# A change to a kernel

A Trainium2 kernel in raw Bass. Each change is traced through the code before it is run; then its result is given, and at the end why.

## The inputs

From the reference program:

~~~python
kernel_name = 'mk_conv_attn_hybrid_d2_conv_nchw512_r4_4478a4'
~~~

The reference program's inputs, by name, type and shape:

~~~text
x: float32 [2, 128, 16, 16]
L0_conv_log_A: float32 [16]
L0_conv_dt_w: float32 [16]
L0_conv_dt_b: float32 []
L0_conv_ln_w: float32 [16, 16]
L0_conv_ln_b: float32 [16, 16]
L1_attn_w_qkv: float32 [384, 128]
L1_attn_w_out: float32 [128, 128]
L1_attn_b_out: float32 [128]
~~~

## The kernel

This version passes the check below.

~~~python
import math
from contextlib import ExitStack
import concourse.bass as bass
from concourse import mybir
F32 = mybir.dt.float32
F16 = mybir.dt.float16
BF16 = mybir.dt.bfloat16
U32 = mybir.dt.uint32
ALU = mybir.AluOpType
ACT = mybir.ActivationFunctionType
AX_X = mybir.AxisListType.X
P = 128
B, C, HW = 2, 128, 256
D = 16
HALVES = HW // P
NT = B * HALVES
ROWS = P // D
GROUP = C // 32
HEADS, HD = 8, 16
PAIRS = HEADS // 2
HG = 4
NG = B * HEADS // HG
VW = 32
EPS = 1e-5
DECAY = -math.log(0.9)
LO, SA, OUT_LO, SHL, SHR = 16, 24, 32, 39, 40
WIN = 4
HOT_N = SHR + 1 - LO
LN_EXP_SET = 6
WARM_Z, WARM_SCAN = 3, 9
SHIFTS_BEFORE_SUMS, SUMS_BEFORE_SHIFTS = (2, 3, 4, 4), (0, 0, 1, 2)
SHIFT_UNIT = 256.0
def conv_attn_ffn(nc, x, log_A, dt_w, dt_b, ln_w, ln_b, w_qkv, w_out, b_out, out):
    with ExitStack() as ctx:
        def sb(name, shape, dt=F32):
            return ctx.enter_context(nc.sbuf_tensor(name, shape, dt))
        def sem(name):
            return ctx.enter_context(nc.semaphore(name))
        x_sb = sb("x_sb", [P, B, HW])
        wqkv_sb = sb("wqkv_sb", [P, 3, P])
        wout_sb = sb("wout_sb", [P, P])
        wout_pad = sb("wout_pad", [P, 2, HG, VW])
        params = sb("params", [5, P])
        loga_bc = sb("loga_bc", [P, D])
        dtb_bc = sb("dtb_bc", [P, 1])
        bout_bc = sb("bout_bc", [P, P])
        wT = sb("wT", [P, 3, P])
        woutT = sb("woutT", [P, 2, P])
        pcol = sb("pcol", [P, 5])
        dtw_blocks = sb("dtw_blocks", [P, ROWS])
        exp_loga = sb("exp_loga", [P, D])
        ident = sb("ident", [P, P])
        ident16 = sb("ident16", [P, P], F16)
        group_avg = sb("group_avg", [P, P])
        row_mask = sb("row_mask", [P, ROWS])
        qmk = sb("qmk", [P, HW], F16)
        ones_v = sb("ones_v", [P, VW])
        win_w = sb("win_w", [P, D])
        iota_i = sb("iota_i", [P, D])
        cst = sb("cst", [P, B, 6])
        cmv = sb("cmv", [P, B, 3])
        gmv = sb("gmv", [P, B, 3])
        negvar = sb("negvar", [P, B])
        rs_in = sb("rs_in", [P, 2, B])
        rs_ln = sb("rs_ln", [P, 2, B])
        rs = sb("rs", [P, 2, B])
        one_s = sb("one_s", [P, B])
        neg_ms = sb("neg_ms", [P, B])
        xh = sb("xh", [P, B, HW])
        y0 = sb("y0", [P, B, HW])
        xn = sb("xn", [P, NT, C])
        sp_abs = sb("sp_abs", [P, NT * ROWS])
        sp_exp = sb("sp_exp", [P, NT * ROWS])
        sp_ln = sb("sp_ln", [P, NT * ROWS])
        sp_relu = sb("sp_relu", [P, NT * ROWS])
        sp_sum = sb("sp_sum", [P, NT * ROWS])
        sp_a = sb("sp_a", [P, NT * ROWS])
        decay = sb("decay", [P, B, D, D])
        hs = sb("hs", [P, NT, C])
        t1 = sb("t1", [P, NT, C])
        t1b = sb("t1b", [P, NT, C])
        tst = sb("tst", [P, NT, 6])
        tmv = sb("tmv", [P, NT, 2])
        tln = sb("tln", [P, NT])
        trs = sb("trs", [P, NT])
        xt = sb("xt", [P, NT, C])
        xtT = sb("xtT", [P, NT * P])
        q_parts = sb("q_parts", [P, NT, HEADS, 2, 2, HD], F16)
        k_parts = sb("k_parts", [P, NT, HEADS, 2, 2, HD], F16)
        qT = sb("qT", [P, HEADS, NT * P], F16)
        kT = sb("kT", [P, HEADS, NT * P], F16)
        v_aug = sb("v_aug", [P, NT, HEADS, VW])
        negmax = sb("negmax", [P, NG, HG, HALVES])
        mparts = sb("mparts", [P, NG, HALVES, HG, VW], F16)
        probs = sb("probs", [P, B * HEADS, HALVES, HW])
        rsum = sb("rsum", [P, NG, HW])
        oT = sb("oT", [P, NG, HW])
        t2 = sb("t2", [P, NT, C])
        fst = sb("fst", [P, NT, 6])
        fmv = sb("fmv", [P, NT, 2])
        fln = sb("fln", [P, NT])
        frs = sb("frs", [P, NT])
        xf = sb("xf", [P, NT, C])
        t3 = sb("t3", [P, NT, C])
        cold = sb("cold", [P, NT, HOT_N])
        mark = sb("mark", [P, NT])
        is_shl = sb("is_shl", [P, NT])
        sgn = sb("sgn", [P, NT])
        either = sb("either", [P, NT])
        off = sb("off", [P, NT])
        cand = sb("cand", [P, NT, 3, D])
        first = sb("first", [P, NT, 3])
        idx = sb("idx", [P, NT, 3], U32)
        val = sb("val", [P, NT], U32)
        amt0 = sb("amt0", [P, NT])
        amt = sb("amt", [P, NT], U32)
        shifted = sb("shifted", [P, NT], U32)
        nib = sb("nib", [P, NT, 2], U32)
        nib_on = sb("nib_on", [P, NT, 2])
        eq = sb("eq", [P, NT, 2, D])
        warm = sb("warm", [P, 512], BF16)
        y_sb = sb("y_sb", [P, B, HW])
        ps = ctx.enter_context(nc.psum_tensor("ps", [P, 8, 512], F32))
        xhT_ps, y0T_ps, aT_ps = ps[:, 0:2, 0:HW], ps[:, 2:4, 0:HW], ps[:, 4:6, 0:HW]
        w_ps = ps[:, 6, :]
        g_ps = ps[:, 7, 0:6].rearrange("p (b k) -> p b k", k=3)
        pcol_ps = ps[:, 5, 0:5]
        z_ps = ps[:, 7, 32:32 + NT * ROWS]
        xtT_ps = ps[:, 0:2, 0:HW]
        qkv_ps = ps[:, 2:6, :]
        qT_ps = [ps[:, 0, :].bitcast(F16), ps[:, 6, :].bitcast(F16)]
        kT_ps = [ps[:, 1, :].bitcast(F16), ps[:, 7, :].bitcast(F16)]
        s1_ps = [ps[:, 0, :], ps[:, 1, :]]
        s2_ps = [ps[:, 2:4, :], ps[:, 4:6, :]]
        woutT_ps = ps[:, 6, 0:2 * P]
        mT_ps = ps[:, 7, 0:HW // 2].bitcast(F16)
        pv_ps, sum_ps = ps[:, 6, 0:HW], ps[:, 7, HW:2 * HW]
        proj_ps, y_ps = ps[:, 0:2, 0:HW], ps[:, 4:6, 0:HW]
        s_x = [sem(f"x{b}_in") for b in range(B)]
        s_wqkv, s_wout, s_params, s_bc = sem("wqkv_in"), sem("wout_in"), sem("params_in"), sem("bc_in")
        s_ident, s_gavg, s_consts, s_pad = sem("ident"), sem("gavg"), sem("consts"), sem("pads")
        s_pool = sem("pool_step")
        s_dve = sem("dve_step")
        s_act = sem("act_step")
        s_gst, s_gps, s_rsin, s_rs = sem("gstats"), sem("gavg_done"), sem("rs_in"), sem("rs_ready")
        s_y0c, s_xh, s_y0 = sem("y0_coefs"), sem("xh_ready"), sem("y0_ready")
        s_xhT, s_y0T, s_pcolT, s_wTp = sem("xhT_done"), sem("y0T_done"), sem("pcolT_done"), sem("wT_done")
        s_pcol, s_dtw, s_wT, s_ela = sem("pcol_ready"), sem("dtw_ready"), sem("wT_ready"), sem("expA_ready")
        s_xnv, s_xna, s_z = sem("xn_dve"), sem("xn_act"), sem("z_done")
        s_warm = sem("warm_ready")
        s_scan, s_tst = sem("scan_done"), sem("tstats_ready")
        s_abs = sem("abs_ready")
        s_spl, s_spa, s_dec, s_aT = sem("softplus_ln"), sem("softplus_a"), sem("decay_ready"), sem("aT_done")
        s_t1, s_tmv, s_trs, s_xt = sem("t1_ready"), sem("tvar_ready"), sem("trs_ready"), sem("xt_ready")
        s_xtTp, s_xtT, s_qkv = sem("xtT_done"), sem("xtT_ready"), sem("qkv_done")
        s_hi, s_v, s_lo = sem("hi_ready"), sem("v_ready"), sem("lo_ready")
        s_qTp, s_kTp, s_even, s_odd = sem("qT_done"), sem("kT_done"), sem("even_stacks"), sem("odd_stacks")
        s_s1, s_max, s_mp, s_mT = sem("s1_done"), sem("max_ready"), sem("mparts_ready"), sem("mT_done")
        s_mre, s_mro = sem("even_shifts"), sem("odd_shifts")
        s_s2, s_exp, s_pv, s_oT = sem("s2_done"), sem("exp_done"), sem("pv_done"), sem("oT_ready")
        s_sum, s_rsum = sem("sums_done"), sem("rsum_ready")
        s_wpad, s_wo, s_woT = sem("wout_padded"), sem("woutT_done"), sem("woutT_ready")
        s_proj, s_t2 = sem("proj_done"), sem("t2_ready")
        s_t1b, s_fmv, s_frs, s_t3 = sem("t1b_ready"), sem("fvar_ready"), sem("frs_ready"), sem("t3_ready")
        s_yT, s_y0s, s_y1, s_out = sem("yT_done"), sem("y0s_ready"), sem("y1s_ready"), sem("out_done")
        block = ctx.enter_context(nc.Block())
        def twice(v):
            return v.rearrange("p (h d) -> p h d", d=HD).unsqueeze(2).broadcast_to([P, HEADS, 2, HD])
        def tiles(b):
            return range(HALVES * b, HALVES * (b + 1))
        @block.sync
        def _(sp):
            xv = x.rearrange("b c h w -> c b (h w)")
            for b in range(B):
                sp.dma_start(x_sb[:, b, :], xv[:, b, :]).then_inc(s_x[b], 16)
            sp.dma_start(wqkv_sb[:], w_qkv.rearrange("(k p) h -> p k h", p=P)).then_inc(s_wqkv, 16)
            sp.dma_start(wout_sb[:], w_out).then_inc(s_wout, 16)
            yv = out.rearrange("b c h w -> c b (h w)")
            for b in range(B):
                sp.wait_ge((s_y0s, s_y1)[b], 1)
                sp.dma_start(yv[:, b, :], y_sb[:, b, :]).then_inc(s_out, 16)
            sp.wait_ge(s_out, 16 * B)
        @block.gpsimd
        def _(pool):
            given = {}
            def link(ins, s=s_pool):
                given[s] = given.get(s, 0) + 1
                ins.then_inc(s, 1)
                pool.wait_ge(s, given[s])
            link(pool.memset(ident[:], 0.0))
            link(pool.memset(group_avg[:], 1.0 / GROUP))
            link(pool.memset(row_mask[:], 1.0))
            link(pool.affine_select(out=ident[:], in_=ident[:], compare_op=ALU.not_equal, fill=1.0, base=0,
                               pattern=[[-1, P]], channel_multiplier=1), s_ident)
            gv = group_avg[:].rearrange("p (g i) -> p g i", i=GROUP)
            link(pool.affine_select(out=gv, in_=gv, compare_op=ALU.is_ge, fill=0.0, base=0,
                                    pattern=[[-GROUP, P // GROUP], [0, GROUP]], channel_multiplier=1))
            link(pool.affine_select(out=gv, in_=gv, compare_op=ALU.is_ge, fill=0.0, base=GROUP - 1,
                               pattern=[[GROUP, P // GROUP], [0, GROUP]], channel_multiplier=-1), s_gavg)
            link(pool.affine_select(out=row_mask[:], in_=row_mask[:], compare_op=ALU.is_ge, fill=0.0, base=0,
                                    pattern=[[-D, ROWS]], channel_multiplier=1))
            link(pool.affine_select(out=row_mask[:], in_=row_mask[:], compare_op=ALU.is_ge, fill=0.0, base=D - 1,
                               pattern=[[D, ROWS]], channel_multiplier=-1), s_gavg)
            pool.wait_ge(s_ident, 1)
            link(pool.tensor_copy(ident16[:], ident[:]), s_consts)
            qv, kv = (m[:].rearrange("p (g a e) t -> p g a e t", a=2, e=2) for m in (qT, kT))
            for e in range(2):
                free = slice(P // 2 * (1 - e), P // 2 * (2 - e))
                link(pool.memset(kT[:].rearrange("p (a e) t -> p a e t", e=2)[free, :, e, :], 0.0))
                for a in range(2):
                    row = P // 2 * (1 - e) + VW * a
                    link(pool.memset(kv[row:row + 2, :, a, e, :], SHIFT_UNIT), s_pad)
                link(pool.memset(qT[:].rearrange("p (a e) t -> p a e t", e=2)[free, :, e, :], 0.0), s_pad)
            link(pool.memset(v_aug[:], 0.0), s_pad)
            link(pool.memset(mparts[:], 0.0), s_pad)
            link(pool.iota(qmk[:], pattern=[[1, HW]], base=0, channel_multiplier=-1,
                           allow_small_or_imprecise_dtypes=True))
            link(pool.tensor_scalar(qmk[:], qmk[:], 0.0, 0.0, ALU.max, ALU.add), s_consts)
            link(pool.memset(wout_pad[:], 0.0))
            pool.wait_ge(s_wout, 16)
            pool.tensor_copy(wout_pad[:].rearrange("p g j w -> p (g j) w")[:, :, 0:HD],
                             wout_sb[:].rearrange("p (h d) -> p h d", d=HD)).then_inc(s_wpad, 1)
            link(pool.memset(ones_v[:], 1.0), s_consts)
            link(pool.iota(iota_i[:], pattern=[[1, D]], base=0, channel_multiplier=0,
                      allow_small_or_imprecise_dtypes=True), s_consts)
            link(pool.iota(win_w[:], pattern=[[1, D]], base=1 << 23, channel_multiplier=0,
                      allow_small_or_imprecise_dtypes=True), s_consts)
            pool.wait_ge(s_bc, 48)
            for b in range(B):
                pool.wait_ge(s_t1, b + 1)
                for t in tiles(b):
                    pool.tensor_tensor(t1b[:, t, :], t1[:, t, :], bout_bc[:], ALU.add).then_inc(s_t1b, 1)
        @block.scalar
        def _(act):
            act.add_instruction(mybir.InstLoadActFuncSet(name=nc.get_next_instruction_name(),
                                                         act_func_set_id=LN_EXP_SET, ins=[], outs=[]))
            lw = ln_w.rearrange("(t a) d -> t (a d)", t=HALVES)
            lb = ln_b.rearrange("(t a) d -> t (a d)", t=HALVES)
            act.dma_start(params[0:2, :], lw).then_inc(s_params, 16)
            act.dma_start(params[2:4, :], lb).then_inc(s_params, 16)
            act.dma_start(params[4:5, :].rearrange("p (r d) -> p r d", d=D),
                          dt_w.rearrange("(a r d) -> a r d", a=1, r=1).broadcast_to([1, ROWS, D])).then_inc(s_params, 16)
            act.dma_start(loga_bc[:], log_A.rearrange("(a d) -> a d", a=1).broadcast_to([P, D])).then_inc(s_bc, 16)
            act.dma_start(dtb_bc[:], dt_b.broadcast_to([P, 1])).then_inc(s_bc, 16)
            act.dma_start(bout_bc[:], b_out.rearrange("(a d) -> a d", a=1).broadcast_to([P, P])).then_inc(s_bc, 16)
            steps = [0]
            def link(ins):
                steps[0] += 1
                ins.then_inc(s_act, 1)
                act.wait_ge(s_act, steps[0])
            act.wait_ge(s_rsin, 1)
            link(act.activation(rs_ln[:], rs_in[:], ACT.Ln))
            act.activation(rs[:], rs_ln[:], ACT.Exp, scale=-0.5).then_inc(s_rs, 1)
            act.wait_ge(s_y0c, 2)
            def y0_part(b):
                act.activation(y0[:, b, :], x_sb[:, b, :], ACT.Identity, bias=neg_ms[:, b:b + 1],
                               scale=one_s[:, b:b + 1]).then_inc(s_y0, 1)
            y0_part(0)
            act.wait_ge(s_pcol, 1)
            act.wait_ge(s_xhT, 2)
            for h in range(HALVES):
                act.activation(xn[:, HALVES + h, :], xhT_ps[:, 1, P * h:P * (h + 1)], ACT.Identity,
                               bias=pcol[:, 2 + h:3 + h], scale=pcol[:, h:h + 1]).then_inc(s_xna, 1)
            y0_part(1)
            act.wait_ge(s_bc, 48)
            act.activation(exp_loga[:], loga_bc[:], ACT.Exp).then_inc(s_ela, 1)
            act.wait_ge(s_z, 1)
            act.activation(sp_abs[:], z_ps, ACT.Abs, bias=dtb_bc[:]).then_inc(s_abs, 1)
            act.wait_ge(s_abs, 1)
            link(act.activation(sp_exp[:], sp_abs[:], ACT.Exp, scale=-1.0))
            act.activation(sp_ln[:], sp_exp[:], ACT.Ln, bias=1.0).then_inc(s_spl, 1)
            for b in range(B):
                act.wait_ge(s_spa, b + 1)
                act.activation(decay[:, b, :, :], sp_a[:, D * b:D * (b + 1)].unsqueeze(2).broadcast_to([P, D, D]),
                               ACT.Exp, scale=-1.0).then_inc(s_dec, 1)
            act.wait_ge(s_wTp, 1)
            act.mul(wT[:, 0, :], w_ps[:, 0:P], 1.0 / (math.sqrt(HD) * DECAY)).then_inc(s_wT, 1)
            act.copy(wT[:, 1:3, :], w_ps[:, P:3 * P].rearrange("p (k h) -> p k h", k=2)).then_inc(s_wT, 1)
            for b in range(B):
                act.wait_ge(s_tmv, 2 * b + 2)
                link(act.activation(tln[:, 2 * b:2 * b + 2], tmv[:, 2 * b:2 * b + 2, 1], ACT.Ln, bias=EPS))
                act.activation(trs[:, 2 * b:2 * b + 2], tln[:, 2 * b:2 * b + 2], ACT.Exp, scale=-0.5)\
                   .then_inc(s_trs, 1)
            def high_parts(t):
                act.wait_ge(s_qkv, t + 1)
                act.copy(q_parts[:, t, :, 0, :, :], twice(qkv_ps[:, t, 0:P])).then_inc(s_hi, 1)
                act.copy(k_parts[:, t, :, :, 0, :], twice(qkv_ps[:, t, P:2 * P])).then_inc(s_hi, 1)
            def v_part(t):
                act.wait_ge(s_lo, 2 * t + 2)
                if t == 0:
                    act.wait_ge(s_pad, 7)
                act.copy(v_aug[:, t, :, 0:HD],
                         qkv_ps[:, t, 2 * P:3 * P].rearrange("p (h d) -> p h d", d=HD)).then_inc(s_v, 1)
            def even_stacks(b):
                for src, dst, s_done in ((qT_ps, qT, s_qTp), (kT_ps, kT, s_kTp)):
                    act.wait_ge(s_done, b + 1)
                    act.copy(dst[:].rearrange("p (a e) t -> p a e t", e=2)[0:P // 2, :, 0, HW * b:HW * (b + 1)],
                             src[b][0:P // 2, :].rearrange("p (a t) -> p a t", a=PAIRS)).then_inc(s_even, 1)
            def even_shifts(g):
                act.wait_ge(s_mT, g + 1)
                act.copy(qT[:].rearrange("p (a e) t -> p a e t", e=2)[P // 2:P, 2 * (g % 2):2 * (g % 2) + 2, 0,
                                                                      HW * (g // 2):HW * (g // 2 + 1)],
                         mT_ps[P // 2:P, :].unsqueeze(1).broadcast_to([P // 2, 2, HW])).then_inc(s_mre, 1)
            for t in range(NT - 1):
                high_parts(t)
            v_part(0)
            v_part(1)
            even_stacks(0)
            high_parts(NT - 1)
            v_part(2)
            v_part(3)
            act.wait_ge(s_wo, 1)
            act.copy(woutT[:].rearrange("p g c -> p (g c)"), woutT_ps).then_inc(s_woT, 1)
            even_stacks(1)
            def token_scale(b):
                act.wait_ge(s_fmv, 2 * b + 2)
                link(act.activation(fln[:, 2 * b:2 * b + 2], fmv[:, 2 * b:2 * b + 2, 1], ACT.Ln, bias=EPS))
                act.activation(frs[:, 2 * b:2 * b + 2], fln[:, 2 * b:2 * b + 2], ACT.Exp, scale=-0.5)\
                   .then_inc(s_frs, 1)
            for c in range(B * HEADS // 2):
                if c % 2 == 0:
                    even_shifts(c // 2)
                act.wait_ge(s_s2, c + 1)
                act.activation(probs[:, 2 * c:2 * c + 2, :, :].rearrange("p h k q -> p (h k q)"),
                               s2_ps[c % 2].rearrange("p a n -> p (a n)"), ACT.Exp, scale=DECAY)\
                   .then_inc(s_exp, 1)
            token_scale(0)
            token_scale(1)
            act.wait_ge(s_yT, B)
            act.copy(y_sb[:, 1, :], y_ps[:, 1, :]).then_inc(s_y1, 1)
        @block.vector
        def _(dve):
            steps = [0]
            def link(*many):
                for ins in many:
                    steps[0] += 1
                    ins.then_inc(s_dve, 1)
                dve.wait_ge(s_dve, steps[0])
            dve.memset(warm[:], 0.0).then_inc(s_warm, 1)
            for b in range(B):
                dve.wait_ge(s_x[b], 16)
                link(dve.bn_stats(cst[:, b, :], x_sb[:, b, :]))
            link(*[dve.bn_aggr(cmv[:, b, 0:2], cst[:, b, :]) for b in range(B)])
            for b in range(B):
                dve.scalar_tensor_tensor(cmv[:, b, 2:3], cmv[:, b, 0:1], cmv[:, b, 0:1], cmv[:, b, 1:2],
                                         ALU.mult, ALU.add).then_inc(s_gst, 1)
            dve.wait_ge(s_gps, 1)
            link(dve.tensor_copy(gmv[:], g_ps))
            link(*[dve.scalar_tensor_tensor(negvar[:, b:b + 1], gmv[:, b, 0:1], gmv[:, b, 0:1], gmv[:, b, 2:3],
                                            ALU.mult, ALU.subtract) for b in range(B)])
            link(dve.tensor_scalar(rs_in[:, 0, :], negvar[:], -1.0, EPS, ALU.mult, ALU.add))
            dve.scalar_tensor_tensor(rs_in[:, 1, :], rs_in[:, 0, :], EPS, cmv[:, :, 1], ALU.mult, ALU.add)\
               .then_inc(s_rsin, 1)
            dve.wait_ge(s_pcolT, 1)
            dve.tensor_copy(pcol[:], pcol_ps).then_inc(s_pcol, 1)
            dve.wait_ge(s_pcol, 1)
            dve.wait_ge(s_gavg, 2)
            dve.tensor_scalar(dtw_blocks[:], row_mask[:], pcol[:, 4:5], None, ALU.mult).then_inc(s_dtw, 1)
            dve.wait_ge(s_rs, 1)
            for b in range(B):
                dve.tensor_scalar(xh[:, b, :], x_sb[:, b, :], cmv[:, b, 0:1], rs[:, 1, b:b + 1],
                                  ALU.subtract, ALU.mult).then_inc(s_xh, 1)
                if b == 0:
                    dve.tensor_scalar(one_s[:], rs[:, 0, :], 1.0, None, ALU.add).then_inc(s_y0c, 1)
                    dve.scalar_tensor_tensor(neg_ms[:], gmv[:, :, 0], -1.0, rs[:, 0, :], ALU.mult, ALU.mult)\
                       .then_inc(s_y0c, 1)
            dve.wait_ge(s_xhT, 1)
            for h in range(HALVES):
                dve.tensor_scalar(xn[:, h, :], xhT_ps[:, 0, P * h:P * (h + 1)], pcol[:, h:h + 1], pcol[:, 2 + h:3 + h],
                                  ALU.mult, ALU.add).then_inc(s_xnv, 1)
            dve.wait_ge(s_abs, 1)
            dve.wait_ge(s_bc, 48)
            link(dve.tensor_scalar(sp_relu[:], z_ps, dtb_bc[:], 0.0, ALU.add, ALU.max))
            dve.wait_ge(s_spl, 1)
            link(dve.tensor_tensor(sp_sum[:], sp_relu[:], sp_ln[:], ALU.add))
            dve.wait_ge(s_ela, 1)
            for b in range(B):
                dve.tensor_tensor(sp_a[:, D * b:D * (b + 1)], sp_sum[:, D * b:D * (b + 1)], exp_loga[:], ALU.mult)\
                   .then_inc(s_spa, 1)
            for b in range(B):
                dve.wait_ge(s_aT, b + 1)
                if b == 0:
                    dve.wait_ge(s_xnv, 2)
                else:
                    dve.wait_ge(s_xna, 2)
                for t in tiles(b):
                    dve.tensor_tensor_scan(hs[:, t, :], aT_ps[:, b, P * (t % 2):P * (t % 2 + 1)], xn[:, t, :], 0.0,
                                           ALU.mult, ALU.add).then_inc(s_scan, 1)
            for b in range(B):
                dve.wait_ge(s_y0T, b + 1)
                dve.wait_ge(s_scan, 2 * b + 2)
                dve.tensor_tensor(t1[:, 2 * b:2 * b + 2, :], y0T_ps[:, b, :].rearrange("p (t c) -> p t c", c=C),
                                  hs[:, 2 * b:2 * b + 2, :], ALU.add).then_inc(s_t1, 1)
            for t in range(NT):
                dve.wait_ge(s_t1, t // 2 + 1)
                dve.bn_stats(tst[:, t, :], t1[:, t, :]).then_inc(s_tst, 1)
                if t % 2 == 1:
                    for u in (t - 1, t):
                        dve.wait_ge(s_tst, u + 1)
                        dve.bn_aggr(tmv[:, u, :], tst[:, u, :]).then_inc(s_tmv, 1)
            for t in range(NT):
                dve.wait_ge(s_trs, t // 2 + 1)
                dve.wait_ge(s_tmv, t + 1)
                dve.tensor_scalar(xt[:, t, :], t1[:, t, :], tmv[:, t, 0:1], trs[:, t:t + 1],
                                  ALU.subtract, ALU.mult).then_inc(s_xt, 1)
            for b in range(B):
                dve.wait_ge(s_xtTp, b + 1)
                dve.tensor_copy(xtT[:, HW * b:HW * (b + 1)], xtT_ps[:, b, :]).then_inc(s_xtT, 1)
            def low_parts(t):
                dve.wait_ge(s_hi, 2 * t + 2)
                dve.tensor_tensor(q_parts[:, t, :, 1, :, :], twice(qkv_ps[:, t, 0:P]), q_parts[:, t, :, 0, :, :],
                                  ALU.subtract).then_inc(s_lo, 1)
                dve.tensor_tensor(k_parts[:, t, :, :, 1, :], twice(qkv_ps[:, t, P:2 * P]), k_parts[:, t, :, :, 0, :],
                                  ALU.subtract).then_inc(s_lo, 1)
            def odd_stacks(b):
                for src, dst, s_done in ((qT_ps, qT, s_qTp), (kT_ps, kT, s_kTp)):
                    dve.wait_ge(s_done, b + 1)
                    dve.tensor_copy(dst[:].rearrange("p (a e) t -> p a e t", e=2)[P // 2:P, :, 1, HW * b:HW * (b + 1)],
                                    src[b][P // 2:P, :].rearrange("p (a t) -> p a t", a=PAIRS)).then_inc(s_odd, 1)
            def odd_shifts(g):
                dve.wait_ge(s_mT, g + 1)
                dve.tensor_copy(qT[:].rearrange("p (a e) t -> p a e t", e=2)[0:P // 2, 2 * (g % 2):2 * (g % 2) + 2, 1,
                                                                             HW * (g // 2):HW * (g // 2 + 1)],
                                mT_ps[0:P // 2, :].unsqueeze(1).broadcast_to([P // 2, 2, HW])).then_inc(s_mro, 1)
            def invert(g):
                dve.wait_ge(s_sum, g + 1)
                dve.reciprocal(rsum[:, g, :], sum_ps).then_inc(s_rsum, 1)
            def normalise(g):
                dve.wait_ge(s_rsum, g + 1)
                dve.wait_ge(s_pv, g + 1)
                dve.tensor_tensor(oT[:, g, :], pv_ps, rsum[:, g, :], ALU.mult).then_inc(s_oT, 1)
            def residual(b):
                dve.wait_ge(s_proj, b + 1)
                dve.wait_ge(s_t1b, 2 * b + 2)
                dve.tensor_tensor(t2[:, 2 * b:2 * b + 2, :], proj_ps[:, b, :].rearrange("p (t c) -> p t c", c=C),
                                  t1b[:, 2 * b:2 * b + 2, :], ALU.add).then_inc(s_t2, 1)
                dve.wait_ge(s_t2, b + 1)
                link(*[dve.bn_stats(fst[:, t, :], t2[:, t, :]) for t in tiles(b)])
                for t in tiles(b):
                    dve.bn_aggr(fmv[:, t, :], fst[:, t, :]).then_inc(s_fmv, 1)
            def token_norm(b):
                dve.wait_ge(s_frs, b + 1)
                dve.wait_ge(s_fmv, 2 * b + 2)
                link(*[dve.tensor_scalar(xf[:, t, :], t2[:, t, :], fmv[:, t, 0:1], frs[:, t:t + 1],
                                         ALU.subtract, ALU.mult) for t in tiles(b)])
            def table():
                link(dve.tensor_scalar(cold[:], xf[:, :, LO:LO + HOT_N], 0.5, 16.0, ALU.is_le, ALU.mult),
                     dve.tensor_scalar(mark[:], xf[:, :, 0], 0.5, None, ALU.is_gt),
                     dve.tensor_scalar(is_shl[:], xf[:, :, SHL], 0.5, None, ALU.is_gt),
                     dve.tensor_scalar(either[:], xf[:, :, SHR], 0.5, None, ALU.is_gt))
                for k in range(3):
                    dve.tensor_tensor(cand[:, :, k, :], cold[:, :, WIN * k:WIN * k + D],
                                      win_w[:].unsqueeze(1).broadcast_to([P, NT, D]), ALU.add).then_inc(s_dve, 1)
                steps[0] += 3
                link(dve.tensor_tensor(either[:], is_shl[:], either[:], ALU.max))
                link(dve.tensor_reduce(first[:], cand[:], AX_X, ALU.min),
                     dve.tensor_tensor(either[:], either[:], mark[:], ALU.mult),
                     dve.tensor_scalar(sgn[:], is_shl[:], 2.0, -1.0, ALU.mult, ALU.add))
                link(dve.tensor_scalar(idx[:], first[:].bitcast(U32), 15, None, ALU.bitwise_and))
                link(dve.tensor_tensor(amt0[:], idx[:, :, 2], sgn[:], ALU.mult),
                     dve.scalar_tensor_tensor(val[:], idx[:, :, 1], 16.0, idx[:, :, 0], ALU.mult, ALU.add))
                link(dve.tensor_scalar(amt[:], amt0[:], 16.0, None, ALU.add),
                     dve.tensor_scalar(off[:], either[:], -32.0, 32.0, ALU.mult, ALU.add))
                link(dve.tensor_tensor(shifted[:], val[:], amt[:], ALU.logical_shift_left),
                     dve.tensor_tensor(t3[:], t2[:], xf[:], ALU.add))
                link(*[dve.tensor_scalar(nib[:, :, k], shifted[:], 16 + 4 * k, 15, ALU.logical_shift_right,
                                         ALU.bitwise_and) for k in range(2)])
                link(dve.tensor_tensor(nib_on[:], nib[:], off[:].unsqueeze(2).broadcast_to([P, NT, 2]), ALU.add))
                link(dve.tensor_tensor(eq[:], iota_i[:].unsqueeze(1).unsqueeze(1).broadcast_to([P, NT, 2, D]),
                                       nib_on[:].unsqueeze(3).broadcast_to([P, NT, 2, D]), ALU.is_equal))
                for k in range(2):
                    window = t3[:, :, OUT_LO + WIN * k:OUT_LO + WIN * k + D]
                    ins = dve.scalar_tensor_tensor(window, eq[:, :, k, :], 2.0, window, ALU.mult, ALU.add)
                    if k == 0:
                        link(ins)
                    else:
                        ins.then_inc(s_t3, 1)
            def largest(h):
                g = h // HG
                dve.wait_ge(s_s1, h + 1)
                dve.tensor_reduce(negmax[:, g, h % HG, :], s1_ps[h % 2].rearrange("p (q k) -> p q k", q=HALVES),
                                  AX_X, ALU.max, negate=True).then_inc(s_max, 1)
                if h % HG == HG - 1:
                    dve.wait_ge(s_max, h + 1)
                    if g == 0:
                        dve.wait_ge(s_pad, 8)
                    nm = negmax[:, g, :, :].rearrange("p (a e) t -> p t e a", e=2)
                    parts = [mparts[:, g, :, :, i].rearrange("p t (e a) -> p t e a", e=2) for i in range(2)]
                    link(*[dve.tensor_scalar(parts[0][:, :, 1 - e, :], nm[:, :, e, :], 1 / SHIFT_UNIT, None, ALU.mult)
                           for e in range(2)])
                    for e in range(2):
                        dve.scalar_tensor_tensor(parts[1][:, :, 1 - e, :], nm[:, :, e, :], 1 / SHIFT_UNIT,
                                                 parts[0][:, :, 1 - e, :], ALU.mult, ALU.subtract).then_inc(s_mp, 1)
            low_parts(0)
            low_parts(1)
            odd_stacks(0)
            low_parts(2)
            largest(0)
            low_parts(3)
            largest(1)
            odd_stacks(1)
            for h in range(2, B * HEADS):
                largest(h)
                if h % HG == 0:
                    odd_shifts(h // HG - 1)
                if h == 11:
                    invert(0)
                if h == 12:
                    normalise(0)
                if h == 15:
                    invert(1)
            odd_shifts(NG - 1)
            normalise(1)
            invert(2)
            residual(0)
            normalise(2)
            token_norm(0)
            invert(3)
            normalise(3)
            residual(1)
            token_norm(1)
            dve.wait_ge(s_consts, 5)
            table()
            dve.wait_ge(s_yT, 1)
            dve.tensor_copy(y_sb[:, 0, :], y_ps[:, 0, :]).then_inc(s_y0s, 1)
        @block.tensor
        def _(pe):
            pe.wait_ge(s_gavg, 2)
            pe.wait_ge(s_gst, B)
            pe.matmul(g_ps, group_avg[:], cmv[:], start=True, stop=True).then_inc(s_gps, 1)
            pe.wait_ge(s_ident, 1)
            pe.wait_ge(s_params, 48)
            pe.transpose(pcol_ps, params[:], ident[0:5, 0:5]).then_inc(s_pcolT, 1)
            pe.wait_ge(s_wqkv, 16)
            for k in range(3):
                last = pe.transpose(w_ps[:, P * k:P * (k + 1)], wqkv_sb[:, k, :], ident[:])
            last.then_inc(s_wTp, 1)
            def keep_warm(n):
                for _ in range(n):
                    pe.matmul(ps[:, 0, :], warm[:, 0:P], warm[:], start=True, stop=True)
            for b in range(B):
                pe.wait_ge(s_xh, b + 1)
                for h in range(HALVES):
                    last = pe.transpose(xhT_ps[:, b, P * h:P * (h + 1)], xh[:, b, P * h:P * (h + 1)],
                                        ident[:])
                last.then_inc(s_xhT, 1)
            for b in range(B):
                pe.wait_ge(s_y0, b + 1)
                for h in range(HALVES):
                    last = pe.transpose(y0T_ps[:, b, P * h:P * (h + 1)], y0[:, b, P * h:P * (h + 1)],
                                        ident[:])
                last.then_inc(s_y0T, 1)
            pe.wait_ge(s_dtw, 1)
            for t in range(NT):
                if t == 0:
                    pe.wait_ge(s_xnv, 2)
                if t == 2:
                    pe.wait_ge(s_xna, 2)
                last = pe.matmul(z_ps[:, ROWS * t:ROWS * (t + 1)], xn[:, t, :], dtw_blocks[:], start=True, stop=True)
            last.then_inc(s_z, 1)
            pe.wait_ge(s_warm, 1)
            keep_warm(WARM_Z)
            for t in range(NT):
                pe.wait_ge(s_dec, t // 2 + 1)
                last = pe.transpose(aT_ps[:, t // 2, P * (t % 2):P * (t % 2 + 1)],
                                    decay[:, t // 2, ROWS * (t % 2):ROWS * (t % 2 + 1), :].rearrange("p r c -> p (r c)"),
                                    ident[:])
                if t % 2 == 1:
                    last.then_inc(s_aT, 1)
            keep_warm(WARM_SCAN)
            for b in range(B):
                for t in tiles(b):
                    pe.wait_ge(s_xt, t + 1)
                    last = pe.transpose(xtT_ps[:, b, P * (t % 2):P * (t % 2 + 1)], xt[:, t, :], ident[:])
                last.then_inc(s_xtTp, 1)
            pe.wait_ge(s_wT, 2)
            pe.wait_ge(s_t1, B)
            for t in range(NT):
                pe.wait_ge(s_xtT, t // 2 + 1)
                pe.matmul(qkv_ps[:, t, 0:3 * P], xtT[:, P * t:P * (t + 1)], wT[:, 0:3, :].rearrange("p k h -> p (k h)"),
                          start=True, stop=True).then_inc(s_qkv, 1)
            pe.wait_ge(s_wpad, 1)
            for g in range(2):
                last = pe.transpose(woutT_ps[:, P * g:P * (g + 1)], wout_pad[:, g, :, :].rearrange("p j w -> p (j w)"),
                                    ident[:])
            last.then_inc(s_wo, 1)
            pe.wait_ge(s_consts, 1)
            def q_and_k(b):
                if b == 1:
                    pe.wait_ge(s_woT, 1)
                for o, s_done, dst in ((0, s_qTp, qT_ps[b]), (1, s_kTp, kT_ps[b])):
                    for t in tiles(b):
                        pe.wait_ge(s_lo, 2 * t + 1 + o)
                        for a in range(PAIRS):
                            src = (k_parts if o else q_parts)[:, t, 2 * a:2 * a + 2, :, :, :]
                            last = pe.transpose(dst[:, HW * a + P * (t % 2):HW * a + P * (t % 2 + 1)],
                                                src.rearrange("p h i j d -> p (h i j d)"), ident16[:])
                    last.then_inc(s_done, 1)
            def scores_by_query(h):
                b, e = h // HEADS, h % HEADS
                if e == 0:
                    pe.wait_ge(s_even, 2 * b + 2)
                    pe.wait_ge(s_odd, 2 * b + 2)
                if h == 0:
                    pe.wait_ge(s_pad, 6)
                if h >= 2:
                    pe.wait_ge(s_max, h - 1)
                for t in range(HALVES):
                    last = pe.matmul(s1_ps[h % 2][:, HW * t:HW * (t + 1)],
                                     qT[:, e, HW * b + P * t:HW * b + P * (t + 1)],
                                     kT[:, e, HW * b:HW * (b + 1)], start=True, stop=True)
                last.then_inc(s_s1, 1)
            def shift_rows(g):
                pe.wait_ge(s_mp, 2 * g + 2)
                if g == 0:
                    pe.wait_ge(s_even, 2 * B)
                    pe.wait_ge(s_odd, 2 * B)
                else:
                    pe.wait_ge(s_mre, g)
                    pe.wait_ge(s_mro, g)
                    if SUMS_BEFORE_SHIFTS[g]:
                        pe.wait_ge(s_rsum, SUMS_BEFORE_SHIFTS[g])
                for t in range(HALVES):
                    last = pe.transpose(mT_ps[:, P * t:P * (t + 1)],
                                        mparts[:, g, t, :, :].rearrange("p h w -> p (h w)"), ident16[:])
                last.then_inc(s_mT, 1)
            def scores_by_key(c):
                g = c // 2
                pe.wait_ge(s_mre, g + 1)
                pe.wait_ge(s_mro, g + 1)
                if c >= 2:
                    pe.wait_ge(s_exp, c - 1)
                if c == 0:
                    pe.wait_ge(s_lo, 2 * NT)
                    pe.wait_ge(s_v, NT)
                    pe.wait_ge(s_consts, 2)
                for i in range(2):
                    h = 2 * c + i
                    b, e = h // HEADS, h % HEADS
                    for t in range(HALVES):
                        dst = s2_ps[c % 2][:, i, HW * t:HW * (t + 1)]
                        pe.matmul(dst, kT[:, e, HW * b + P * t:HW * b + P * (t + 1)], qT[:, e, HW * b:HW * (b + 1)],
                                  start=True, stop=False)
                        last = pe.matmul(dst[:, P * t:HW], ident16[:], qmk[:, 0:HW - P * t], start=False, stop=True)
                last.then_inc(s_s2, 1)
            def values(g):
                b = g // 2
                if g > 0:
                    pe.wait_ge(s_oT, g)
                for t in range(HALVES):
                    for j in range(HG):
                        last = pe.matmul(pv_ps[VW * j:VW * (j + 1), :],
                                         v_aug[:, 2 * b + t, HG * (g % 2) + j, :], probs[:, HG * g + j, t, :],
                                         start=(t == 0), stop=(t == HALVES - 1))
                last.then_inc(s_pv, 1)
            def sums(g):
                if g == 0:
                    pe.wait_ge(s_consts, 3)
                pe.wait_ge(s_exp, 2 * g + 2)
                if g > 0:
                    pe.wait_ge(s_rsum, g)
                shifts = SHIFTS_BEFORE_SUMS[g]
                pe.wait_ge(s_mre, shifts)
                pe.wait_ge(s_mro, shifts)
                for t in range(HALVES):
                    for j in range(HG):
                        last = pe.matmul(sum_ps[VW * j:VW * (j + 1), :], ones_v[:], probs[:, HG * g + j, t, :],
                                         start=(t == 0), stop=(t == HALVES - 1))
                last.then_inc(s_sum, 1)
            def project(b):
                pe.wait_ge(s_oT, 2 * b + 2)
                pe.wait_ge(s_max, B * HEADS)
                for t in range(HALVES):
                    for g in range(2):
                        last = pe.matmul(proj_ps[:, b, P * t:P * (t + 1)], oT[:, 2 * b + g, P * t:P * (t + 1)],
                                         woutT[:, g, :], start=(g == 0), stop=(g == 1))
                last.then_inc(s_proj, 1)
            def output():
                pe.wait_ge(s_t3, 1)
                pe.wait_ge(s_exp, B * HEADS // 2)
                for b in range(B):
                    for t in range(HALVES):
                        last = pe.transpose(y_ps[:, b, P * t:P * (t + 1)], t3[:, 2 * b + t, :], ident[:])
                    last.then_inc(s_yT, 1)
            q_and_k(0)
            scores_by_query(0)
            scores_by_query(1)
            q_and_k(1)
            for h in range(2, B * HEADS):
                scores_by_query(h)
                if h % HG == 0:
                    shift_rows(h // HG - 1)
                if h >= 5 and h % 2 == 1:
                    scores_by_key((h - 5) // 2)
                if h == 10:
                    sums(0)
                if h == 11:
                    values(0)
                if h == 14:
                    sums(1)
            values(1)
            shift_rows(3)
            scores_by_key(6)
            sums(2)
            scores_by_key(7)
            project(0)
            values(2)
            sums(3)
            values(3)
            project(1)
            output()
_INS = ["x", "L0_conv_log_A", "L0_conv_dt_w", "L0_conv_dt_b", "L0_conv_ln_w", "L0_conv_ln_b",
        "L1_attn_w_qkv", "L1_attn_w_out", "L1_attn_b_out"]
_OUTS = [((2, 128, 16, 16), "float32")]
def kernel(**inputs):
    import numpy as _np
    import concourse.bacc as _bacc
    from concourse import mybir as _mybir
    from concourse.bass_utils import run_bass_kernel_spmd as _run
    nc = _bacc.Bacc("TRN2", target_bir_lowering=False, num_devices=1)
    arrays, args = {}, []
    for name in _INS:
        a = _np.ascontiguousarray(inputs[name])
        if a.ndim == 0:
            a = a.reshape(1, 1)
        arrays[f"in_{name}_dram"] = a
        args.append(nc.dram_tensor(f"in_{name}_dram", a.shape, _mybir.dt.from_np(a.dtype), kind="ExternalInput").ap())
    for i, (shape, dtype) in enumerate(_OUTS):
        dt = _mybir.dt.from_np(_np.dtype(dtype))
        args.append(nc.dram_tensor(f"out_{i}_dram", shape, dt, kind="ExternalOutput").ap())
    conv_attn_ffn(nc, *args)
    r = _run(nc, [arrays], core_ids=[0])
    return r.results[0]["out_0_dram"]
~~~

## The check

Each version is built for the chip and then run in the instruction-level simulator with its race detector on. The run must end, and the outputs must be finite and agree with the reference within bounds. A version can fail by a data race, a semaphore race, a deadlock, NaN or inf, wrong values, a read of memory that it has not written, or a refusal by the build. The simulator fills memory that was never written with NaN and refuses most reads of bytes that still belong to an earlier tile. The race detector takes semaphore waits and drains, with what follows from them, as order. Queue order serves between TensorE's matmuls and transposes, except in the row-tile case below; on another engine it does not order a compute instruction's write after an earlier compute instruction's read, whatever the distance. It also counts as data races, when nothing orders them, two engines on one PSUM bank and 32-partition quadrant, reads included; two matmuls from different row tiles of one tiling mode into one bank and quadrant; and two Pool instructions in which different Q7 cores both read or both write the same 16 partitions, the cores being counted from each operand's start partition. A wait on an engine's compute instruction covers its earlier compute instructions. Most reads of SBUF or PSUM bytes last written under another tensor's name are refused, padding included.

## Change 1, to the kernel above

~~~diff
--- before.py
+++ after.py
@@ -93,6 +93,7 @@
         negmax = sb("negmax", [P, NG, HG, HALVES])
         mparts = sb("mparts", [P, NG, HALVES, HG, VW], F16)
         probs = sb("probs", [P, B * HEADS, HALVES, HW])
+        ln_sum = sb("ln_sum", [P, NG, HW])
         rsum = sb("rsum", [P, NG, HW])
         oT = sb("oT", [P, NG, HW])
         t2 = sb("t2", [P, NT, C])
@@ -129,10 +130,10 @@
         xtT_ps = ps[:, 0:2, 0:HW]
         qkv_ps = ps[:, 2:6, :]
         qT_ps = [ps[:, 0, :].bitcast(F16), ps[:, 6, :].bitcast(F16)]
-        kT_ps = [ps[:, 1, :].bitcast(F16), ps[:, 7, :].bitcast(F16)]
+        kT_ps = [ps[:, 1, :].bitcast(F16), ps[:, 6, :].bitcast(F16)]
         s1_ps = [ps[:, 0, :], ps[:, 1, :]]
         s2_ps = [ps[:, 2:4, :], ps[:, 4:6, :]]
-        woutT_ps = ps[:, 6, 0:2 * P]
+        woutT_ps = ps[:, 7, 0:2 * P]
         mT_ps = ps[:, 7, 0:HW // 2].bitcast(F16)
         pv_ps, sum_ps = ps[:, 6, 0:HW], ps[:, 7, HW:2 * HW]
         proj_ps, y_ps = ps[:, 0:2, 0:HW], ps[:, 4:6, 0:HW]
@@ -158,7 +159,7 @@
         s_s1, s_max, s_mp, s_mT = sem("s1_done"), sem("max_ready"), sem("mparts_ready"), sem("mT_done")
         s_mre, s_mro = sem("even_shifts"), sem("odd_shifts")
         s_s2, s_exp, s_pv, s_oT = sem("s2_done"), sem("exp_done"), sem("pv_done"), sem("oT_ready")
-        s_sum, s_rsum = sem("sums_done"), sem("rsum_ready")
+        s_sum, s_lns, s_rsum = sem("sums_done"), sem("ln_sum_ready"), sem("rsum_ready")
         s_wpad, s_wo, s_woT = sem("wout_padded"), sem("woutT_done"), sem("woutT_ready")
         s_proj, s_t2 = sem("proj_done"), sem("t2_ready")
         s_t1b, s_fmv, s_frs, s_t3 = sem("t1b_ready"), sem("fvar_ready"), sem("frs_ready"), sem("t3_ready")
@@ -301,22 +302,28 @@
                 act.copy(qT[:].rearrange("p (a e) t -> p a e t", e=2)[P // 2:P, 2 * (g % 2):2 * (g % 2) + 2, 0,
                                                                       HW * (g // 2):HW * (g // 2 + 1)],
                          mT_ps[P // 2:P, :].unsqueeze(1).broadcast_to([P // 2, 2, HW])).then_inc(s_mre, 1)
-            for t in range(NT - 1):
-                high_parts(t)
+            high_parts(0)
+            high_parts(1)
+            even_stacks(0)
+            high_parts(2)
+            high_parts(3)
             v_part(0)
             v_part(1)
-            even_stacks(0)
-            high_parts(NT - 1)
+            act.wait_ge(s_wo, 1)
+            act.copy(woutT[:].rearrange("p g c -> p (g c)"), woutT_ps).then_inc(s_woT, 1)
             v_part(2)
             v_part(3)
-            act.wait_ge(s_wo, 1)
-            act.copy(woutT[:].rearrange("p g c -> p (g c)"), woutT_ps).then_inc(s_woT, 1)
             even_stacks(1)
             def token_scale(b):
                 act.wait_ge(s_fmv, 2 * b + 2)
                 link(act.activation(fln[:, 2 * b:2 * b + 2], fmv[:, 2 * b:2 * b + 2, 1], ACT.Ln, bias=EPS))
                 act.activation(frs[:, 2 * b:2 * b + 2], fln[:, 2 * b:2 * b + 2], ACT.Exp, scale=-0.5)\
                    .then_inc(s_frs, 1)
+            def invert(g):
+                act.wait_ge(s_sum, g + 1)
+                act.activation(ln_sum[:, g, :], sum_ps, ACT.Ln).then_inc(s_lns, 1)
+                act.wait_ge(s_lns, g + 1)
+                act.activation(rsum[:, g, :], ln_sum[:, g, :], ACT.Exp, scale=-1.0).then_inc(s_rsum, 1)
             for c in range(B * HEADS // 2):
                 if c % 2 == 0:
                     even_shifts(c // 2)
@@ -324,7 +331,11 @@
                 act.activation(probs[:, 2 * c:2 * c + 2, :, :].rearrange("p h k q -> p (h k q)"),
                                s2_ps[c % 2].rearrange("p a n -> p (a n)"), ACT.Exp, scale=DECAY)\
                    .then_inc(s_exp, 1)
+                if c in (3, 5):
+                    invert(c // 2 - 1)
+            invert(2)
             token_scale(0)
+            invert(3)
             token_scale(1)
             act.wait_ge(s_yT, B)
             act.copy(y_sb[:, 1, :], y_ps[:, 1, :]).then_inc(s_y1, 1)
@@ -414,6 +425,8 @@
                                   ALU.subtract).then_inc(s_lo, 1)
             def odd_stacks(b):
                 for src, dst, s_done in ((qT_ps, qT, s_qTp), (kT_ps, kT, s_kTp)):
+                    if b == 1 and dst is kT:
+                        largest(5)
                     dve.wait_ge(s_done, b + 1)
                     dve.tensor_copy(dst[:].rearrange("p (a e) t -> p a e t", e=2)[P // 2:P, :, 1, HW * b:HW * (b + 1)],
                                     src[b][P // 2:P, :].rearrange("p (a t) -> p a t", a=PAIRS)).then_inc(s_odd, 1)
@@ -422,9 +435,6 @@
                 dve.tensor_copy(qT[:].rearrange("p (a e) t -> p a e t", e=2)[0:P // 2, 2 * (g % 2):2 * (g % 2) + 2, 1,
                                                                              HW * (g // 2):HW * (g // 2 + 1)],
                                 mT_ps[0:P // 2, :].unsqueeze(1).broadcast_to([P // 2, 2, HW])).then_inc(s_mro, 1)
-            def invert(g):
-                dve.wait_ge(s_sum, g + 1)
-                dve.reciprocal(rsum[:, g, :], sum_ps).then_inc(s_rsum, 1)
             def normalise(g):
                 dve.wait_ge(s_rsum, g + 1)
                 dve.wait_ge(s_pv, g + 1)
@@ -494,28 +504,28 @@
             low_parts(0)
             low_parts(1)
             odd_stacks(0)
+            largest(0)
+            largest(1)
             low_parts(2)
-            largest(0)
+            largest(2)
             low_parts(3)
-            largest(1)
+            largest(3)
+            largest(4)
+            odd_shifts(0)
             odd_stacks(1)
-            for h in range(2, B * HEADS):
+            largest(6)
+            largest(7)
+            for h in range(8, B * HEADS):
                 largest(h)
                 if h % HG == 0:
                     odd_shifts(h // HG - 1)
-                if h == 11:
-                    invert(0)
                 if h == 12:
                     normalise(0)
-                if h == 15:
-                    invert(1)
             odd_shifts(NG - 1)
             normalise(1)
-            invert(2)
             residual(0)
             normalise(2)
             token_norm(0)
-            invert(3)
             normalise(3)
             residual(1)
             token_norm(1)
@@ -586,9 +596,11 @@
             last.then_inc(s_wo, 1)
             pe.wait_ge(s_consts, 1)
             def q_and_k(b):
-                if b == 1:
-                    pe.wait_ge(s_woT, 1)
                 for o, s_done, dst in ((0, s_qTp, qT_ps[b]), (1, s_kTp, kT_ps[b])):
+                    if b == 1 and o == 1:
+                        scores_by_query(6)
+                        pe.wait_ge(s_even, 2 * b + 1)
+                        pe.wait_ge(s_odd, 2 * b + 1)
                     for t in tiles(b):
                         pe.wait_ge(s_lo, 2 * t + 1 + o)
                         for a in range(PAIRS):
@@ -613,13 +625,12 @@
             def shift_rows(g):
                 pe.wait_ge(s_mp, 2 * g + 2)
                 if g == 0:
-                    pe.wait_ge(s_even, 2 * B)
-                    pe.wait_ge(s_odd, 2 * B)
+                    pe.wait_ge(s_woT, 1)
                 else:
                     pe.wait_ge(s_mre, g)
                     pe.wait_ge(s_mro, g)
                     if SUMS_BEFORE_SHIFTS[g]:
-                        pe.wait_ge(s_rsum, SUMS_BEFORE_SHIFTS[g])
+                        pe.wait_ge(s_lns, SUMS_BEFORE_SHIFTS[g])
                 for t in range(HALVES):
                     last = pe.transpose(mT_ps[:, P * t:P * (t + 1)],
                                         mparts[:, g, t, :, :].rearrange("p h w -> p (h w)"), ident16[:])
@@ -630,9 +641,9 @@
                 pe.wait_ge(s_mro, g + 1)
                 if c >= 2:
                     pe.wait_ge(s_exp, c - 1)
-                if c == 0:
-                    pe.wait_ge(s_lo, 2 * NT)
-                    pe.wait_ge(s_v, NT)
+                if c < B:
+                    pe.wait_ge(s_lo, 2 * HALVES * (c + 1))
+                    pe.wait_ge(s_v, HALVES * (c + 1))
                     pe.wait_ge(s_consts, 2)
                 for i in range(2):
                     h = 2 * c + i
@@ -656,9 +667,10 @@
             def sums(g):
                 if g == 0:
                     pe.wait_ge(s_consts, 3)
+                    pe.wait_ge(s_odd, 2 * B)
                 pe.wait_ge(s_exp, 2 * g + 2)
                 if g > 0:
-                    pe.wait_ge(s_rsum, g)
+                    pe.wait_ge(s_lns, g)
                 shifts = SHIFTS_BEFORE_SUMS[g]
                 pe.wait_ge(s_mre, shifts)
                 pe.wait_ge(s_mro, shifts)
@@ -683,14 +695,19 @@
                         last = pe.transpose(y_ps[:, b, P * t:P * (t + 1)], t3[:, 2 * b + t, :], ident[:])
                     last.then_inc(s_yT, 1)
             q_and_k(0)
-            scores_by_query(0)
-            scores_by_query(1)
+            for h in range(5):
+                scores_by_query(h)
+            shift_rows(0)
+            scores_by_query(5)
             q_and_k(1)
-            for h in range(2, B * HEADS):
+            scores_by_key(0)
+            scores_by_query(7)
+            scores_by_key(1)
+            for h in range(8, B * HEADS):
                 scores_by_query(h)
                 if h % HG == 0:
                     shift_rows(h // HG - 1)
-                if h >= 5 and h % 2 == 1:
+                if h % 2 == 1:
                     scores_by_key((h - 5) // 2)
                 if h == 10:
                     sums(0)
~~~

### Trace

1. Diff in order.
- New SBUF `ln_sum` [128, 4, 256] F32.
- `kT_ps[1]` moves from bank 7 to bank 6, the bank of `qT_ps[1]`. `woutT_ps` moves from bank 6 to bank 7.
- New semaphore `s_lns`.
- ACT: `even_stacks(0)` comes after two `high_parts`; the woutT copy comes before `v_part(2)`; `invert` becomes Ln then Exp, placed after c=3 and c=5, then around `token_scale`.
- DVE: `invert` is removed, `largest(5)` goes inside `odd_stacks(1)`, and `largest`, `low_parts` and `odd_shifts(0)` are reordered.
- PE: `q_and_k(1)` loses its `s_woT` wait and gains `scores_by_query(6)` plus waits for 3; `shift_rows(0)` waits `s_woT`; later shifts and sums wait `s_lns`; `scores_by_key` waits per batch; `sums(0)` waits `s_odd`; the order of calls changes.

2. Space and names. `ln_sum` adds 4 KiB. The largest tensor, `probs`, is 32 KiB, the others are 8 KiB or less, and the total stays far below the usable size. `largest` and `scores_by_query` are called inside functions defined earlier in the text, but the calls run after all definitions. Their `last` variables are separate locals.

3. woutT in bank 7. Could `z_ps` or `g_ps` still be read when PE writes it? ACT's Abs and DVE's `sp_relu` feed `sp_a`, then `s_dec`, which PE awaited before the `aT_ps` transposes. `g_ps` was copied before `s_rsin`. The next writer is `shift_rows(0)`, and `pe.wait_ge(s_woT, 1)` covers ACT's copy.

4. Bank 6 shared by q and k of batch 1. Earlier `w_ps` reads end at `s_wT` 2. The q transposes signal `s_qTp` 2. The k transposes wait `s_even >= 3` and `s_odd >= 3`; each stack engine increments 1, 2 for batch 0 and 3 after its q copy of batch 1. Both q reads are therefore finished. ACT reads partitions 0-63 and DVE 64-127, which are different quadrants. `values(0)` writes bank 6 at h=11, after query 8 waited for 4 and 4.

5. Can the start of the queues deadlock? PE `q_and_k(0)` needs `s_lo` up to 4, which needs `s_hi` 4; ACT's first two `high_parts` supply that. `even_stacks(0)` and `odd_stacks(0)` bring both counts to 2. Queries 0 and 1 run, then `largest(0)` and `largest(1)`. ACT does `high_parts(2)` and `high_parts(3)`, so DVE's `low_parts(2)` gets `s_hi` 6. Query 2 needs `s_max` 1, query 3 needs 2, and query 4 needs 3, given by `largest(2)`. `low_parts(3)` gives `s_lo` 8, so `v_part(3)` can run. `largest(3)` gives `s_mp` 2, and query 4 lets `largest(4)` run before `odd_shifts(0)`.

6. Middle of that chain. `shift_rows(0)` has `s_mp` 2 and `s_woT` 1 (ACT after `v_part(1)`, needing `s_lo` 4). Query 5 needs `s_max` 4. `q_and_k(1)` writes q with `s_lo` 5 and 7; query 6 needs `s_max` 5, from `largest(4)`. DVE finishes `odd_shifts(0)` on `s_mT` 1, copies q (`s_odd` 3), then runs `largest(5)` on `s_s1` 6. ACT reaches its q copy without needing DVE's later work. PE writes k, and both engines copy it. No cycle appears.

7. Does query 6 overwrite a live bank 0? Its previous user is query 4, read by `largest(4)`, covered by 5. Query 7 waits for 6 on bank 1, which is `largest(5)`. The score signals still come in order 0..7, so each `s_s1` count names the right head.

8. Shift writes into `qT`. `odd_shifts(0)` writes heads 1 and 3 and `even_shifts(0)` heads 0 and 2, batch 0. Queries 0-3 must have read them already; they precede the `shift_rows(0)` signal, and the Trainium skill's TensorE page says matmuls start and complete in program order. Group 1 likewise follows query 7. Batch 1 stacks use columns 256-511, disjoint from the batch 0 reads.

9. `scores_by_key(0)` writes banks 2 and 3, the qkv tiles 0 and 1. `s_lo >= 4` and `s_v >= 2` are their last reads. c=1 writes banks 4 and 5 after `s_lo >= 8` and `s_v >= 4`. `s_mre` and `s_mro` 1 come before. c=2 at h=9 needs `s_exp` 1 and shifts 2: ACT supplies `even_shifts(1)` at c=2, and DVE supplies `odd_shifts(1)` after `largest(8)`.

10. Bank 7 now has ACT reading all 128 partitions of the sums while DVE reads mT on partitions 0-63. Can they overlap? The skill's PSUM page counts read against read in one bank and quadrant as a collision.
- `sums(0)` waits for both shift counts to reach 2, so `invert(0)` follows `odd_shifts(1)`. `shift_rows(2)` waits `s_lns` 1, so `odd_shifts(2)` follows the Ln.
- `sums(1)` waits shifts 3 and `s_lns` 1; `shift_rows(3)` waits `s_lns` 2.
- `sums(2)` waits shifts 4 and `s_lns` 2; `sums(3)` waits `s_lns` 3, and no shift remains.
Every pair is ordered. Using `s_lns` rather than `s_rsum` is enough because only the Ln reads PSUM.

11. Late deadlock test. `shift_rows(2)` at h=12 needs `invert(0)`, which follows exp c=3; `scores_by_key(3)` ran at h=11 and `sums(0)` at h=10. `sums(1)` at h=14 needs `even_shifts(2)`, at c=4 after `invert(0)`. `invert(1)` follows c=5, issued at h=15. `values(1)` needs `normalise(0)`, which DVE does at h=12 after `odd_shifts(2)`. `shift_rows(3)` then has `s_lns` 2 and `s_mp` 8. `sums(2)` needs shifts 4, which ACT does at c=6.

12. Tail. `invert(2)` follows c=7 and needs `s_sum` 3, so `sums(3)` proceeds. `project(0)` needs `normalise(1)`; `residual(0)` gives `s_fmv` 2 for `token_scale(0)`. `values(3)` needs `s_oT` 3, from `normalise(2)`, which needs only `invert(2)`. ACT then does `invert(3)` on `s_sum` 4, and `normalise(3)`, `project(1)`, `residual(1)` and `token_scale(1)` follow in order.

13. The new operands. Ln reads F32 PSUM on ACT and writes SBUF; `act.wait_ge(s_lns, g + 1)` separates Ln from Exp, and `normalise` waits `s_rsum`. All 32 rows of each head get a positive sum through `ones_v`. The masked distances raise a weight by at most about exp(0.105*255), near 5e11, so the sum stays finite and its log is near 30 at most. Fp32 rounding there costs a few millionths relative. The skill's ScalarE page says one set holds both exp and ln.

14. Forecast. The riskiest access is ACT's Ln on bank 7 beside DVE's mT reads, closed by the shift waits in `sums` and the `s_lns` waits in `shift_rows`. The double use of bank 6 is closed by the two waits for 3. No fault was found, so the version should pass.

Verdict before the run: it passes the check (chance of passing: 92 in 100).

### Result

The version passed the check.

## Why change 1 passed

A near version deadlocked:

~~~text
DeadlockException: Deadlock detected!
simulate(): machine quiescent with 26 timeline(s) still parked — deadlock:
  core 0 I-212: parked on SemWait { wait: SyncWait { sync_type: semaphore, id: 156, ant_name: Some("mT_done"), wait_mode: sem_ge_imm, wait_value: Some(3), wait_reg: None }, receive_overhead_ns: 8 }
  core 0 I-411: parked on SemWait { wait: SyncWait { sync_type: semaphore, id: 156, ant_name: Some("mT_done"), wait_mode: sem_ge_imm, wait_value: Some(3), wait_reg: None }, receive_overhead_ns: 7 }
[cut]
~~~

From that version to this one:

~~~diff
--- before.py
+++ after.py
@@ -332,6 +332,6 @@
                                s2_ps[c % 2].rearrange("p a n -> p (a n)"), ACT.Exp, scale=DECAY)\
                    .then_inc(s_exp, 1)
-                if c in (4, 5):
-                    invert(c - 4)
+                if c in (3, 5):
+                    invert(c // 2 - 1)
             invert(2)
             token_scale(0)
~~~

The tightest place is where ACT's `invert(0)` sits among the key-score exponentials. `even_shifts(2)` runs at the start of c=4 and waits for `s_mT` 3. That count comes from `shift_rows(2)`, and `SUMS_BEFORE_SHIFTS[2]` is 1, so PE first waits for `s_lns` 1, the Ln in `invert(0)`.

`if c in (3, 5):` with `invert(c // 2 - 1)` puts that Ln after c=3, ahead of `even_shifts(2)`. Its input is available: `sums(0)` is issued at h=10 and `scores_by_key(3)` at h=11, both before `shift_rows(2)` at h=12. Likewise `invert(1)` after c=5 precedes `even_shifts(3)`, whose `shift_rows(3)` needs `s_lns` 2.

The near version ran `invert(0)` only after c=4. ACT then waited in `even_shifts(2)` for PE, while PE waited for an Ln queued behind that wait. Its message shows two waits on `mT_done` for 3. These are likely `even_shifts(2)` on ACT and `odd_shifts(2)` on DVE, since only those two calls wait for that value. The rule comes from the code: a wait holds everything behind it in its engine's stream, so the increment it depends on must not need a later instruction there.

The trace in hindsight. The forecast was right. Step 11 decided it: it placed `invert(0)` after exp c=3, ahead of `even_shifts(2)` at c=4, and took `shift_rows(2)` and `shift_rows(3)` through `s_lns` 1 and 2. It did not spell out that `even_shifts(2)` itself waits for `s_mT` 3.

Step 12 is false in "which needs only `invert(2)`": `normalise(2)` also waits for `s_pv` 3 from `values(2)`, and it stands behind `residual(0)`, which waits for `s_proj` 1. PE issues `project(0)` and `values(2)` before `values(3)`, so no cycle follows.

The result settles for the simulator the sharing of banks 6 and 7 and the accuracy of Ln followed by Exp. A chip run is not run.

To carry over. When work moves to another engine's in-order stream, check for each moved signal that no wait ahead of it on that engine depends, through other engines, on that same signal.
